# A change to a kernel

A Trainium2 kernel in raw Bass. Each change is traced through the code before it is run; then its result is given, and at the end why.

## The inputs

From the reference program:

~~~python
kernel_name = 'mk_decoder_preln_d1_seqx_r4_f9e012'
~~~

The reference program's inputs, by name, type and shape:

~~~text
x: float32 [1, 2048, 256]
ctx_1024: float32 [1, 1601, 256]
mask_BxSxS2_bf1: bool [1, 2048, 1601]
L0_attn_Wq: float32 [256, 256]
L0_attn_bq: float32 [256]
L0_attn_Wv: float32 [256, 256]
L0_attn_bv: float32 [256]
L0_attn_anomaly_matrix: float32 [256, 256]
L0_xattn_Wq: float32 [256, 256]
L0_xattn_Wkv: float32 [256, 512]
L0_xattn_Wo: float32 [256, 256]
L0_ffn_W1: float32 [4, 256, 1024]
L0_ffn_b1: float32 [4, 1024]
L0_ffn_W2: float32 [4, 1024, 256]
L0_ffn_b2: float32 [4, 256]
L0_ffn_Wg: float32 [256, 4]
L0_ffn_bg: float32 [4]
~~~

## The kernel

This version passes the check below. Parts that the changes do not touch are left out, as marked.

~~~python
# ... lines 1 to 4 stand in the diff
ALU = mybir.AluOpType
ACT = mybir.ActivationFunctionType
AX = mybir.AxisListType
F32 = mybir.dt.float32
F32R = mybir.dt.float32r
F16 = mybir.dt.float16
BF16 = mybir.dt.bfloat16
U8 = mybir.dt.uint8
I32 = mybir.dt.int32
U32 = mybir.dt.uint32
P = 128
N = 2048
D = 256
C = D // P
T = N // P
M = 1601
H = 4
HD = D // H
KB = 402
MP = 4 * KB
MC = -(-M // P)
MLAST = M - (MC - 1) * P
NB = N // 512
E = 4
# ... lines 29 to 32 left out
MAX_CAP = 3.0e38
MASKED = 3.4e38
REGION = N + P
SPARE = E * REGION
REC = D + 4
# ... lines 38 to 59 stand in the diff
def emit(nc, io, ctx):
    def sb(name, shape, dt, on=None):
        return (on or ctx).enter_context(nc.sbuf_tensor(name, shape, dt))
    def sem(name):
        return ctx.enter_context(nc.semaphore(name))
    u_dram = nc.dram_tensor("u_dram", [T, P, 2 * C, P], F32, kind="Internal").ap()
    rows_dram = nc.dram_tensor("rows_dram", [XROWS, REC], F32, kind="Internal").ap()
    scores = ctx.enter_context(nc.psum_tensor("scores", [P, 4, 512], F32))
    flip = ctx.enter_context(nc.psum_tensor("flip", [P, 3, 512], F32))
    self_out = flip[:, 2, :]
    cross_out = ctx.enter_context(nc.psum_tensor("cross_out", [P, 512], F32))
    ident = sb("ident", [P, P], F32)
# ... lines 72 to 77 left out
    expert_w = sb("expert_w", [P, E], F32)
# ... lines 79 to 84 stand in the diff
    wo_cross = sb("wo_cross", [P, 2, C, D], F32R)
# ... lines 86 to 104 left out
    rows = sb("rows", [P, RING, REC], F32, ffn)
# ... lines 106 to 114 left out
    rs_f = sb("rs_f", [P, 2], F32, ffn)
# ... lines 116 to 122 stand in the diff
    biases_loaded = sem("biases_loaded")
    pro = ExitStack()
    w_raw = sb("w_raw", [P, 3, C, D], F32, pro)
# ... lines 126 to 129 left out
    v_tmp = sb("v_tmp", [P, 2, D], F32, pro)
# ... lines 131 to 139 left out
    bv_row = sb("bv_row", [P, D], F32, pro)
# ... lines 141 to 153 left out
    loop = ExitStack()
# ... lines 155 to 161 stand in the diff
    ps_cross = sb("ps_cross", [P, 4, 2, 512], F16, loop)
    x1 = sb("x1", [P, D], F32, loop)
    x1_old = sb("x1_old", [P, D], F32, loop)
    xn = sb("xn", [P, D], F32, loop)
    xt = sb("xt", [P, 2, C, P], F32R, loop)
    qs = sb("qs", [P, H, 2, HD], F32R, loop)
    qt = sb("qt", [P, H, P], F32R, loop)
    o_tile = sb("o_tile", [P, H, HD], F32, loop)
    ot = sb("ot", [P, 2, C, P], F32R, loop)
    xn3 = sb("xn3", [P, D], F32, loop)
    x3t = sb("x3t", [P, C, P], F32, loop)
    bs1 = sb("bs1", [P, 6], F32, loop)
# ... lines 174 to 179 left out
    smax = sb("smax", [P, NB], F32, loop)
    sneg = sb("sneg", [P, 1], F32, loop)
    sden = sb("sden", [P, 2], F32, loop)
    ssum = sb("ssum", [P, 1], F32, loop)
    scoef = sb("scoef", [P, 2], F32, loop)
# ... lines 185 to 187 left out
    logits = sb("logits", [P, E], F32, loop)
# ... lines 189 to 191 left out
    rank_e = sb("rank_e", [P, E], F32, loop)
    record = sb("record", [P, REC], F32, loop)
    pads = sb("pads", [P, REC], F32, loop)
    dest = sb("dest", [P, 1], F32, loop)
# ... lines 196 to 201 stand in the diff
    rows_scaled = sem("rows_scaled")
# ... lines 203 to 216 left out
    pro_v_hi = sem("pro_v_hi")
    pro_v_lo = sem("pro_v_lo")
# ... lines 219 to 232 left out
    norm_step = sem("norm_step")
# ... lines 234 to 238 left out
    x_loaded = sem("x_loaded")
    mask_loaded = sem("mask_loaded")
    scores_ready = sem("scores_ready")
    max_part = sem("max_part")
# ... lines 243 to 249 stand in the diff
    norm_ready = sem("norm_ready")
    coef_step = sem("coef_step")
    x1_ready = sem("x1_ready")
    stats1 = sem("stats1")
    rstd1 = sem("rstd1")
    xn_ready = sem("xn_ready")
    xn_flipped = sem("xn_flipped")
    xt_hi = sem("xt_hi")
    xt_lo = sem("xt_lo")
    q_ready = sem("q_ready")
    qs_hi = sem("qs_hi")
    qs_lo = sem("qs_lo")
    q_flipped = sem("q_flipped")
    qt_ready = sem("qt_ready")
# ... lines 264 to 267 left out
    cross_exp_ready = sem("cross_exp_ready")
    cross_flipped = sem("cross_flipped")
    cross_p_hi = sem("cross_p_hi")
    cross_p_lo = sem("cross_p_lo")
    cross_p_used = sem("cross_p_used")
    o_summed = sem("o_summed")
    o_step = sem("o_step")
    o_ready = sem("o_ready")
    o_flipped = sem("o_flipped")
    ot_hi = sem("ot_hi")
    ot_lo = sem("ot_lo")
    wo_ready = sem("wo_ready")
    x2_ready = sem("x2_ready")
    x1_copied = sem("x1_copied")
# ... lines 282 to 286 left out
    xn3_ready = sem("xn3_ready")
    x3_flipped = sem("x3_flipped")
    x3t_ready = sem("x3t_ready")
    gate_ready = sem("gate_ready")
    logits_ready = sem("logits_ready")
    gate_step = sem("gate_step")
    onehot_ready = sem("onehot_ready")
    rank_ready = sem("rank_ready")
    rank_added = sem("rank_added")
    rank_used = sem("rank_used")
# ... lines 297 to 330 left out
    f_y = sem("f_y")
# ... lines 332 to 344 stand in the diff
            body(j, j)
# ... lines 346 to 358 left out
    def _(sp):
# ... lines 360 to 399 left out
        def body(j, k):
            if 1 <= k <= T - 1:
                sp.wait_ge(bias_ready, j)
                loads_m(j)
# ... lines 404 to 409 stand in the diff
        sp.wait_ge(x1_ready, T)
# ... lines 411 to 444 left out
    def _(pool):
        pool.memset(ident[:, :], 0.0).then_inc(constants_set, 1)
        pool.memset(below[:, :], 1.0).then_inc(constants_set, 1)
# ... lines 448 to 453 stand in the diff
                  allow_small_or_imprecise_dtypes=True).then_inc(constants_set, 1)
        pool.iota(seen[:, :], pattern=[[REGION, E]], base=0, channel_multiplier=0,
                  allow_small_or_imprecise_dtypes=True).then_inc(constants_set, 1)
# ... lines 457 to 472 left out
        pool.wait_ge(constants_set, CONSTANTS)
        for g in range(4):
            cols = slice(4 * g, 4 * g + 4)
# ... lines 476 to 481 stand in the diff
        pool.memset(mask_bias[:, M:MP], PAD_BIAS).then_inc(padding_set, 1)
# ... lines 483 to 560 left out
    def _(pe):
        def three(out, lhs, rhs, first=True, last=True):
            n = 0
            for c in range(C):
                for a, b in ((0, 0), (0, 1), (1, 0)):
                    mm = pe.matmul(out, lhs(a, c), rhs(b, c), start=(n == 0 and first), stop=(n == 3 * C - 1 and last))
                    n += 1
            return mm
# ... lines 569 to 627 left out
        def self_scores(j, k, n):
            if n == 0:
                pe.wait_ge(u_loaded, 16 * (j + 1))
            if k >= 2:
                pe.wait_ge(cross_max_half if n < 2 else cross_max_ready, 4 * (j - 1))
            elif k == 1:
# ... lines 634 to 653 stand in the diff
            if h == 0 and half == 0:
                pe.wait_ge(qt_ready, j)
            if h == 0 and k < T:
                pe.wait_ge(self_exp, 2 * j + half + 1)
            if h > 0 or k >= T:
                pe.wait_ge(cross_max_ready if half else cross_max_half, 4 * (j - 1) + h)
            for n in (2 * half, 2 * half + 1):
                for part in range(2):
                    mm = pe.matmul(scores[:, n, 0:KB], qt[:, h, :], keys_cross[:, part, h, n * KB:(n + 1) * KB],
# ... lines 663 to 681 stand in the diff
                          vals_cross[0:rows, m, h, :, :], start=(m == 0), stop=False, skip_group_check=True)
# ... lines 683 to 691 stand in the diff
                    tr = pe.transpose(out[:, c * P:(c + 1) * P], src[:, c * P:(c + 1) * P], ident[:, :])
                return tr
            return work
        def flip_queries(out):
            for h in range(H):
                tr = pe.transpose(out[:, h * P:(h + 1) * P], qs[:, h, :, :].bitcast(F32), ident[:, :])
            return tr
        def gate(out):
            for c in range(C):
                mm = pe.matmul(out[:, 0:E], x3t[:, c, :], wg[:, c, :], start=(c == 0), stop=(c == C - 1))
            return mm
        def rank(out):
            pe.matmul(out[:, 0:E], below[:, :], onehot16[:, :], start=True, stop=True)
            return pe.matmul(out[:, E:2 * E], ones[:, :], onehot16[:, :], start=True, stop=True)
        def body(j, k):
            a, b, c = k < T, 1 <= k <= T, k >= 2
# ... lines 708 to 866 stand in the diff
        def flip_x(b, k):
            pe.wait_ge(f_xn, b + 1)
            for c in range(C):
                tr = pe.transpose(self_out[:, c * P:(c + 1) * P], xn_f[:, c * P:(c + 1) * P], ident[:, :])
# ... lines 871 to 906 left out
    def _(act):
        def copy(out, in_, **kw):
            return act.activation(out, in_, ACT.Copy, **kw)
# ... lines 910 to 929 left out
        for g in range(GROUPS):
# ... lines 931 to 934 left out
            if g < GROUPS - 1:
# ... lines 936 to 942 stand in the diff
                for dup in range(2):
                    copy(wk_dup[:, 0, :, :, dup, :], w2_raw[:, 0, :, :].rearrange("p c (h d) -> p c h d", h=H)).then_inc(cross_w_hi, 1)
                for n, w in ((1, wv_cross), (2, wq_cross), (3, wo_cross)):
                    copy(w[:, 0, :, :], w2_raw[:, n, :, :]).then_inc(cross_w_hi, 1)
# ... lines 947 to 968 left out
        def weights_hi(n):
            e = n % E
            act.wait_ge(w_loaded[n % 2], 16 * (n // 2 + 1))
            if n < E:
                copy(w1s[:, 0, :, e * DF:(e + 1) * DF], w_stage[:, n % 2, :].rearrange("p (c n) -> p c n", c=C)).then_inc(w_hi, 1)
            else:
# ... lines 975 to 995 stand in the diff
                act.activation(barrier[:, 1:2], ident[:, 0:1], ACT.Gelu).then_inc(gelu_table, 1)
            if c:
# ... lines 998 to 1004 stand in the diff
                weights_hi(0)
            if b:
# ... lines 1007 to 1020 stand in the diff
            if c:
                cross_hi(j, k, 3, 1)
                cross_hi(j, k, 3, 2)
# ... lines 1024 to 1045 stand in the diff
                cross_hi(j, k, 0, 0)
                cross_exp(j, k, 0, 1)
                cross_exp(j, k, 1, 0)
                cross_hi(j, k, 0, 1)
                cross_hi(j, k, 0, 2)
                cross_hi(j, k, 0, 3)
            if k == T:
                weights_hi(2)
            if b:
                cross_exp(j, k, 1, 1)
                cross_hi(j, k, 1, 0)
                cross_hi(j, k, 1, 1)
            if c:
# ... lines 1059 to 1065 stand in the diff
                cross_hi(j, k, 1, 3)
            if k == T:
                weights_hi(3)
            if b:
                cross_hi(j, k, 2, 0)
                cross_exp(j, k, 2, 1)
                cross_hi(j, k, 2, 1)
                cross_exp(j, k, 3, 0)
                cross_exp(j, k, 3, 1)
        def self_exps(j, k, half):
# ... lines 1076 to 1083 stand in the diff
                           accum_out=sden[:, half:half + 1]).then_inc(self_exp, 1)
        def cross_exp(j, k, h, half):
            if half == 0:
# ... lines 1087 to 1121 left out
    def _(dve):
        def low(out, full, hi):
            return dve.tensor_tensor(out, full, hi, ALU.subtract)
# ... lines 1125 to 1162 left out
        for n in range(3):
            if n == 1:
                scale_rows(0)
            dve.wait_ge(self_w_hi, n + 1)
# ... lines 1167 to 1175 stand in the diff
                cols = slice(g * 512, (g + 1) * 512)
                dve.scalar_tensor_tensor(out=keys_self[:, 1, o, cols], in0=scores[:, o, :], scalar=bq_col[:, o:o + 1],
                                         in1=keys_self[:, 0, o, cols].bitcast(F32), op0=ALU.add,
                                         op1=ALU.subtract).then_inc(pro_q_lo, 1)
# ... lines 1180 to 1183 left out
            for n in range(4):
                dve.wait_ge(pro_v_ready, 4 * g + n - n % 2 + 2)
                if 4 * g + n >= 2:
                    dve.wait_ge(pro_v_hi, 4 * g + n - 1)
                    dve.wait_ge(pro_v_lo, 4 * g + n - 1)
                dve.tensor_tensor(v_tmp[:, n % 2, :], scores[:, 2 + n // 2, (n % 2) * D:(n % 2 + 1) * D], bv_row[:, :],
                                  ALU.add).then_inc(pro_v_biased, 1)
                if n % 2:
# ... lines 1192 to 1199 stand in the diff
            if g == 0:
# ... lines 1201 to 1215 left out
        for g in range(4):
            for h in range(H):
# ... lines 1218 to 1232 left out
                if g >= 2:
                    for m in value_chunks(H * (g - 2) + h):
                        dve.wait_ge(cross_v_hi, m + 1)
                        dve.wait_ge(v_scale_step, 4)
# ... lines 1237 to 1242 stand in the diff
        dve.wait_ge(prologue_done, 3)
        def weights_lo(n, part=None):
# ... lines 1245 to 1248 left out
            else:
                w, cols, ch = w2s, slice(e * D, (e + 1) * D), FC
            at = slice(0, ch) if part is None else slice(part * ch // 2, (part + 1) * ch // 2)
            op = low(w[:, 1, at, cols], w_stage[:, n % 2, :].rearrange("p (c n) -> p c n", c=ch)[:, at, :],
                     w[:, 0, at, cols].bitcast(F32))
# ... lines 1254 to 1268 stand in the diff
        def cross_max(j, k, h, half):
            dve.wait_ge(cross_scores_ready, 8 * (j - 1) + 2 * h + half + 1)
            if half == 0:
# ... lines 1272 to 1283 left out
        def body(j, k):
# ... lines 1285 to 1289 left out
            if c:
# ... lines 1291 to 1297 stand in the diff
                part_max(j, k, 2)
            if c:
                cross_lo(j, k, 2, 3)
            if k == T:
# ... lines 1302 to 1313 stand in the diff
                dve.wait_ge(o_step, 3 * (j - 1) - 2)
                dve.reciprocal(xcoef[:, 0, :], xcoef[:, 2, :]).then_inc(o_step, 1)
# ... lines 1316 to 1328 left out
            if a:
# ... lines 1330 to 1337 stand in the diff
                                  AX.X, ALU.add).then_inc(o_summed, 1)
                dve.wait_ge(o_step, 3 * (j - 1))
                dve.wait_ge(o_summed, j - 1)
                dve.tensor_tensor(o_tile[:, :, :], o_tile[:, :, :],
# ... lines 1342 to 1352 stand in the diff
            if a:
                dve.wait_ge(self_exp, 2 * j + 2)
                dve.tensor_tensor(ssum[:, :], sden[:, 0:1], sden[:, 1:2], ALU.add).then_inc(sum_ready, 1)
                dve.wait_ge(sum_ready, j + 1)
                dve.reciprocal(scoef[:, 0:1], ssum[:, :]).then_inc(coef_step, 1)
                dve.wait_ge(coef_step, 2 * j + 1)
                dve.wait_ge(norm_ready, j + 1)
                dve.tensor_tensor(scoef[:, 1:2], scoef[:, 0:1], norm_col[:, :], ALU.mult).then_inc(coef_step, 1)
            if b:
                cross_max(j, k, 1, 1)
# ... lines 1363 to 1369 stand in the diff
                dve.bn_aggr(mv3[:, :], bs3[:, :]).wait_op(constants_set, CONSTANTS, "sem-ge").then_inc(mean3, 1)
                dve.wait_ge(mean3, j - 1)
                dve.tensor_scalar(rs3[:, 0:1], mv3[:, 1:2], EPS, None, ALU.add).then_inc(stats3, 1)
            if k == T + 1:
# ... lines 1374 to 1387 stand in the diff
                                  ALU.mult).then_inc(xn3_ready, 1)
# ... lines 1389 to 1397 stand in the diff
                cross_lo(j, k, 0, 3)
            if k == T:
                weights_lo(2)
# ... lines 1401 to 1412 stand in the diff
                cross_max(j, k, 3, 0)
                cross_lo(j, k, 1, 3)
# ... lines 1415 to 1443 left out
        def gates(j, k, part):
            def after(n):
# ... lines 1446 to 1452 stand in the diff
                after(1)
                dve.scalar_tensor_tensor(out=gsc[:, 1, :], in0=logits[:, :], scalar=gsc[:, 0, 0:1], in1=expert_w[:, :],
                                         op0=ALU.is_equal, op1=ALU.mult).then_inc(gate_step, 1)
                after(2)
                dve.tensor_reduce(gsc[:, 2, 0:1], gsc[:, 1, :], AX.X, ALU.max).then_inc(gate_step, 1)
            else:
# ... lines 1459 to 1465 left out
                if k > 2:
                    dve.wait_ge(rank_ready, j - 2)
# ... lines 1468 to 1476 stand in the diff
            dve.wait_ge(dest_step, j - 1)
# ... lines 1478 to 1609 left out
~~~

## The check

Each version is built for the chip and then run in the instruction-level simulator with its race detector on. The run must end, and the outputs must be finite and agree with the reference within bounds. A version can fail by a data race, a semaphore race, a deadlock, NaN or inf, wrong values, a read of memory that it has not written, or a refusal by the build. The simulator fills memory that was never written with NaN and refuses most reads of bytes that still belong to an earlier tile.

## Change 1, to the kernel above

~~~diff
--- before.py
+++ after.py
@@ -1,4 +1,5 @@
 from contextlib import ExitStack
+import math
 import numpy as np
 import concourse.bass as bass
 from concourse import mybir
@@ -38,22 +39,18 @@
 BLOCKS = T + E - 1
 XROWS = SPARE + E * P
 V_TOP = 4096.0
+SELF_V_TOP = 32768.0
+SELF_P_TOP = 16384.0
 XHALF = 2 * 512
 RING = 4
 NOBODY = 65536.0
 NG = -(-MC // 4)
 XG = [range(4 * g, min(4 * g + 4, MC)) for g in range(NG)]
-BANKS = {("x", 2, 2): 0, ("x", 2, 3): 1, ("xn",): 2, ("x", 3, 0): 0, ("xq",): 2, ("qs",): 2,
-         ("x", 3, 1): 1, ("x", 3, 2): 2, ("s", 0): 0, ("x", 3, 3): 1, ("s", 1): 2, ("s", 2): 0,
-         ("sum",): 2, ("s", 3): 0, ("o",): 1, ("x", 0, 0): 0, ("wo",): 1, ("x", 0, 1): 1,
-         ("x", 0, 2): 0, ("x", 0, 3): 2, ("x", 1, 0): 1, ("x", 1, 1): 0, ("x3",): 2, ("x", 1, 2): 1,
-         ("gate",): 2, ("x", 1, 3): 0, ("x", 2, 0): 1, ("x", 2, 1): 2, ("rank",): 0}
-def stage_of(use):
-    if use[0] in ("s", "sum"):
-        return 0
-    if use[0] in ("xn", "xq", "qs") or (use[0] == "x" and (use[1] < 2 or use[1:] in ((2, 0), (2, 1)))):
-        return 1
-    return 2
+def cross_bank(h, g):
+    return (NG * h + g) % 2
+SMALL = 2
+def group_of(j, h, g):
+    return 16 * (j - (2 if h == 3 or h == 2 and g >= 2 else 1)) + NG * h + g
 def build(nc, io):
     with ExitStack() as ctx:
         emit(nc, io, ctx)
@@ -79,6 +76,9 @@
     seen = sb("seen", [P, E], F32)
     norms = sb("norms", [P, T], F32)
     v_scale = sb("v_scale", [P, 2], F32)
+    self_v = sb("self_v", [P, 5], F32)
+    shift = sb("shift", [P, NB], F32)
+    no_max = sb("no_max", [P, NB], F32)
     bg_row = sb("bg_row", [P, E], F32)
     wg = sb("wg", [P, C, E], F32)
     wq_cross = sb("wq_cross", [P, 2, C, D], F32R)
@@ -116,7 +116,9 @@
     ffn.close()
     keep = ctx.enter_context(ExitStack())
     keys_self = sb("keys_self", [P, 2, C, N], F32R, keep)
-    vals_self = sb("vals_self", [P, T, 2, D], F32R, keep)
+    vals_self = sb("vals_self", [P, T, 2, D], F16, keep)
+    self_p = sb("self_p", [P, 2, N], F16, keep)
+    self_pt = sb("self_pt", [P, 2, T, P], F16, keep)
     constants_set = sem("constants_set")
     s_wload = [sem(f"s_wload{i}") for i in range(8)]
     x_rows_loaded = [sem(f"x_rows_loaded{g}") for g in range(4)]
@@ -155,7 +157,6 @@
     u_tile = sb("u_tile", [P, 2 * C, P], F32R, loop)
     x_tile = sb("x_tile", [P, D], F32, loop)
     exp_self = sb("exp_self", [P, N], F32, loop)
-    ps_self = sb("ps_self", [P, 4, 2, 512], F32R, loop)
     mask_tile = sb("mask_tile", [P, M], U8, loop)
     mask_bias = sb("mask_bias", [P, MP], BF16, loop)
     exp_cross = sb("exp_cross", [P, 2, MP], F32, loop)
@@ -196,6 +197,9 @@
     dest_i = sb("dest_i", [P, 1], U32, loop)
     loop.close()
     self_w_loaded = sem("self_w_loaded")
+    self_v_part = sem("self_v_part")
+    self_v_top = sem("self_v_top")
+    self_v_step = sem("self_v_step")
     pro_stats = sem("pro_stats")
     pro_powers = sem("pro_powers")
     pro_var_ready = sem("pro_var_ready")
@@ -243,7 +247,7 @@
     self_max = sem("self_max")
     self_exp = sem("self_exp")
     sum_ready = sem("sum_ready")
-    self_flipped = sem("self_flipped")
+    self_turned = sem("self_turned")
     self_p_hi = sem("self_p_hi")
     self_p_lo = sem("self_p_lo")
     self_p_used = sem("self_p_used")
@@ -332,13 +336,11 @@
     f_base = sem("f_base")
     f_out = sem("f_out")
     f_stored = sem("f_stored")
-    def bank(use):
-        return BANKS[use]
     GROUPS = N // 512
     def value_chunks(n):
         return range(MC * n // (2 * H), MC * (n + 1) // (2 * H))
     block = ctx.enter_context(nc.Block())
-    CONSTANTS = 15
+    CONSTANTS = 16
     MIDDLE = 5
     def run_pipeline(eng, body):
         for j in (0, 1, 2):
@@ -404,6 +406,17 @@
             if k < T - 1:
                 sp.wait_ge(scores_ready, 4 * j + 4)
                 loads_a(j + 1)
+            if k < T:
+                for half in range(2):
+                    at = slice(half * N // 2, (half + 1) * N // 2)
+                    to = slice(half * T // 2, (half + 1) * T // 2)
+                    sp.wait_ge(self_p_hi, 2 * j + half + 1)
+                    if k >= 1:
+                        sp.wait_ge(self_p_used, 2 * j)
+                    sp.dma_start_transpose(out=self_pt[:, 0, to, :], in_=self_p[:, 0, at]).then_inc(self_turned, 16)
+                    sp.wait_ge(self_p_lo, 2 * j + half + 1)
+                    sp.dma_start_transpose(out=self_pt[:, 1, to, :], in_=self_p[:, 1, at]).then_inc(self_turned, 16)
+            if k < T - 1:
                 sp.wait_ge(x1_ready, j + 1)
                 loads_x(j + 1)
         run_pipeline(sp, body)
@@ -448,6 +461,7 @@
         pool.memset(ones[:, :], 1.0).then_inc(constants_set, 1)
         pool.memset(minus_half[:, :], -0.5).then_inc(constants_set, 1)
         pool.memset(plus_half[:, :], 0.5).then_inc(constants_set, 1)
+        pool.memset(shift[:, :], -math.log(SELF_P_TOP)).then_inc(constants_set, 1)
         pool.iota(token[:, :], pattern=[[0, 1]], base=0, channel_multiplier=1,
                   allow_small_or_imprecise_dtypes=True).then_inc(constants_set, 1)
         pool.iota(expert_w[:, :], pattern=[[-1, E]], base=E, channel_multiplier=0,
@@ -476,6 +490,9 @@
             pool.wait_ge(pro_var_ready, g + 1)
             pool.tensor_tensor(rstd_pro[:, cols], var_eps[:, cols], minus_half[:, cols], ALU.pow).then_inc(pro_powers, 1)
             pool.tensor_tensor(std_pro[:, cols], mv_pro[:, cols, 1], plus_half[:, cols], ALU.pow).then_inc(pro_powers, 1)
+            if g == 0:
+                pool.wait_ge(self_v_part, 1)
+                pool.partition_all_reduce(self_v[:, 1:2], self_v[:, 0:1], P, bass.bass_isa.ReduceOp.max).then_inc(self_v_top, 1)
         pool.wait_ge(v_max_part, 4)
         pool.partition_all_reduce(v_max[:, 1, :], v_max[:, 0, :], P, bass.bass_isa.ReduceOp.max).then_inc(v_pool_step, 1)
         pool.wait_ge(prologue_done, 3)
@@ -634,20 +651,11 @@
                 pe.wait_ge(self_exp, 1 + n // 2)
             three(scores[:, n, :], lambda a, c: u_tile[:, a * C + c, :],
                   lambda b, c: keys_self[:, b, c, n * 512:(n + 1) * 512]).then_inc(scores_ready, 1)
-        def self_flip(j, k, g):
-            use = ("s", g)
-            if g % 2 == 0:
-                pe.wait_ge(self_exp, 2 * j + g // 2 + 1)
-            for n in range(4):
-                m = 4 * g + n
-                tr = pe.transpose(flip[:, bank(use), n * P:(n + 1) * P], exp_self[:, m * P:(m + 1) * P], ident[:, :])
-            tr.then_inc(self_flipped, 1)
-        def self_values(j, k, g):
-            pe.wait_ge(self_p_lo, 4 * j + g + 1)
-            for n in range(4):
-                m = 4 * g + n
+        def self_values(j, k, half):
+            pe.wait_ge(self_turned, 64 * j + 32 * half + 32)
+            for m in range(half * T // 2, (half + 1) * T // 2):
                 for a, b in ((0, 0), (0, 1), (1, 0)):
-                    mm = pe.matmul(self_out[:, 0:D], ps_self[:, g, a, n * P:(n + 1) * P], vals_self[:, m, b, :],
+                    mm = pe.matmul(self_out[:, 0:D], self_pt[:, a, m, :], vals_self[:, m, b, :],
                                    start=(m == 0 and a == 0 and b == 0), stop=(m == T - 1 and a == 1))
             mm.then_inc(self_p_used, 1)
         def cross_scores(j, k, h, half):
@@ -663,19 +671,20 @@
                                    start=(part == 0), stop=(part == 1))
             mm.then_inc(cross_scores_ready, 1)
         def cross_flip(j, k, h, g):
-            use = ("x", h, g)
-            t = j - stage_of(use)
+            n = group_of(j, h, g)
             if g % 2 == 0:
-                pe.wait_ge(cross_exp_ready, 8 * t + 2 * h + g // 2 + 1)
+                pe.wait_ge(cross_exp_ready, n // 2 + 1)
+            if not (k == 1 and h == 0 and g < 2):
+                pe.wait_ge(cross_p_lo, n - 1)
             for n, m in enumerate(XG[g]):
                 rows = P if m < MC - 1 else MLAST
-                tr = pe.transpose(flip[0:rows, bank(use), n * P:(n + 1) * P], exp_cross[:, h % 2, m * P:m * P + rows], ident[:, :])
+                tr = pe.transpose(flip[0:rows, cross_bank(h, g), n * P:(n + 1) * P], exp_cross[:, h % 2, m * P:m * P + rows], ident[:, :])
             tr.then_inc(cross_flipped, 1)
         def cross_values(j, k, h, g):
-            t = j - (2 if (h, g) in ((2, 0), (2, 1)) else stage_of(("x", h, g)))
-            pe.wait_ge(cross_p_lo, 16 * t + 4 * h + g + 1)
+            at = group_of(j, h, g) + (0 if h != 2 or g >= 2 else -16)
+            pe.wait_ge(cross_p_lo, at + 1)
             if h == 0 and g == 0 and k >= 2:
-                pe.wait_ge(o_summed, t)
+                pe.wait_ge(o_summed, j - 1)
             for n, m in enumerate(XG[g]):
                 rows = P if m < MC - 1 else MLAST
                 pe.matmul(cross_out[:, h * P:(h + 1) * P], ps_cross[0:rows, g, 0, n * P:(n + 1) * P],
@@ -683,9 +692,9 @@
                 mm = pe.matmul(cross_out[:, h * P:h * P + HD], ps_cross[0:rows, g, 1, n * P:(n + 1) * P],
                                vals_cross[0:rows, m, h, 0, :], start=False, stop=(m == MC - 1), skip_group_check=True)
             mm.then_inc(cross_p_used, 1)
-        def small(use, j, k, ready, value, filled, work):
+        def small(ready, value, filled, work):
             pe.wait_ge(ready, value)
-            work(flip[:, bank(use), :]).then_inc(filled, 1)
+            work(flip[:, SMALL, :]).then_inc(filled, 1)
         def flip_row(src):
             def work(out):
                 for c in range(C):
@@ -708,159 +717,102 @@
             if a:
                 self_scores(j, k, 0)
             if c:
-                if k == 2:
-                    pe.wait_ge(cross_p_lo, 16 * j - 24)
-                else:
+                cross_flip(j, k, 2, 2)
+            if a:
+                self_scores(j, k, 1)
+            if c:
+                cross_flip(j, k, 2, 3)
+            if b:
+                if k > 2:
                     pe.wait_ge(rank_used, j - 2)
-                cross_flip(j, k, 2, 2)
-            if a:
-                self_scores(j, k, 1)
-            if c:
-                pe.wait_ge(cross_p_lo, 16 * j - 23)
-                cross_flip(j, k, 2, 3)
-            if b:
-                if k == 1:
-                    pe.wait_ge(x1_ready, j)
-                else:
-                    pe.wait_ge(cross_p_lo, 16 * j - 22)
-                small(("xn",), j, k, xn_ready, j, xn_flipped, flip_row(xn))
+                small(xn_ready, j, xn_flipped, flip_row(xn))
             if a:
                 self_scores(j, k, 2)
             if c:
-                pe.wait_ge(cross_p_lo, 16 * j - 21)
                 cross_flip(j, k, 3, 0)
             if b:
-                pe.wait_ge(xt_lo, j)
-                small(("xq",), j, k, xt_lo, j, q_ready,
+                small(xt_lo, j, q_ready,
                       lambda out: three(out[:, 0:D], lambda a, c: xt[:, a, c, :], lambda b, c: wq_cross[:, b, c, :]))
             if a:
                 self_scores(j, k, 3)
             if c:
                 cross_values(j, k, 2, 0)
-            if b:
-                pe.wait_ge(qs_lo, j)
-                small(("qs",), j, k, qs_lo, j, q_flipped, flip_queries)
-            if c:
                 cross_values(j, k, 2, 1)
+            if b:
+                small(qs_lo, j, q_flipped, flip_queries)
+            if c:
+                cross_flip(j, k, 3, 1)
                 cross_values(j, k, 2, 2)
+                cross_flip(j, k, 3, 2)
                 cross_values(j, k, 2, 3)
-                pe.wait_ge(cross_p_lo, 16 * j - 20)
-                cross_flip(j, k, 3, 1)
+                cross_values(j, k, 3, 0)
+            if b:
+                cross_scores(j, k, 0, 0)
+            if c:
+                cross_flip(j, k, 3, 3)
+                cross_values(j, k, 3, 1)
+            if b:
+                cross_scores(j, k, 0, 1)
+            if c:
+                cross_values(j, k, 3, 2)
+            if b:
+                cross_scores(j, k, 1, 0)
+            if c:
+                cross_values(j, k, 3, 3)
+            if b:
+                cross_flip(j, k, 0, 0)
+                cross_scores(j, k, 1, 1)
+            if c:
                 if k == T + 1:
-                    pe.wait_ge(cross_p_lo, 16 * j - 22)
-                else:
+                    pe.wait_ge(rank_used, j - 2)
+                small(o_ready, j - 1, o_flipped, flip_row(o_tile[:, :, :].rearrange("p h d -> p (h d)")))
+            if b:
+                cross_flip(j, k, 0, 1)
+                cross_values(j, k, 0, 0)
+            if c:
+                small(ot_lo, j - 1, wo_ready,
+                      lambda out: three(out[:, 0:D], lambda a, c: ot[:, a, c, :], lambda b, c: wo_cross[:, b, c, :]))
+            if b:
+                cross_flip(j, k, 0, 2)
+                cross_values(j, k, 0, 1)
+            if a:
+                if c:
+                    pe.wait_ge(x2_ready, j - 1)
+                elif b:
                     pe.wait_ge(qt_ready, j)
-                cross_flip(j, k, 3, 2)
-                cross_values(j, k, 3, 0)
-            if b:
-                cross_scores(j, k, 0, 0)
-            if a:
-                if k == 1:
-                    pe.wait_ge(self_p_lo, 4 * j)
-                elif k > 0:
-                    pe.wait_ge(cross_p_lo, 16 * j - 19)
-                self_flip(j, k, 0)
-            if c:
-                cross_values(j, k, 3, 1)
-                pe.wait_ge(cross_p_lo, 16 * j - 18)
-                cross_flip(j, k, 3, 3)
-            if a:
-                if k == 1:
-                    pe.wait_ge(qt_ready, j)
-                elif k > 0:
-                    pe.wait_ge(cross_p_lo, 16 * j - 17)
-                self_flip(j, k, 1)
-            if b:
-                cross_scores(j, k, 0, 1)
-            if c:
-                cross_values(j, k, 3, 2)
-            if a:
-                pe.wait_ge(self_p_lo, 4 * j + 1)
-                self_flip(j, k, 2)
-            if b:
-                cross_scores(j, k, 1, 0)
-            if c:
-                cross_values(j, k, 3, 3)
-            if a:
-                pe.wait_ge(self_p_lo, 4 * j + 2)
                 self_values(j, k, 0)
-                pe.wait_ge(self_p_lo, 4 * j + 3)
-                self_flip(j, k, 3)
-            if b:
-                cross_scores(j, k, 1, 1)
-            if c:
-                pe.wait_ge(cross_p_lo, 16 * j - 16)
-                small(("o",), j, k, o_ready, j - 1, o_flipped, flip_row(o_tile[:, :, :].rearrange("p h d -> p (h d)")))
-            if a:
-                self_values(j, k, 1)
-            if b:
-                if k == T:
-                    pe.wait_ge(cross_p_lo, 16 * j - 19)
-                else:
-                    pe.wait_ge(self_p_lo, 4 * j + 4)
-                cross_flip(j, k, 0, 0)
-            if c:
-                pe.wait_ge(ot_lo, j - 1)
-                small(("wo",), j, k, ot_lo, j - 1, wo_ready,
-                      lambda out: three(out[:, 0:D], lambda a, c: ot[:, a, c, :], lambda b, c: wo_cross[:, b, c, :]))
-            if a:
-                self_values(j, k, 2)
-                self_values(j, k, 3)
-            if b:
-                if k > 1:
-                    pe.wait_ge(x2_ready, j - 1)
-                cross_flip(j, k, 0, 1)
-                pe.wait_ge(cross_p_lo, 16 * j - 15)
-                cross_flip(j, k, 0, 2)
-                cross_values(j, k, 0, 0)
-                if k == T:
-                    pe.wait_ge(cross_p_lo, 16 * j - 17)
-                else:
-                    pe.wait_ge(x1_ready, j + 1)
+            if b:
                 cross_flip(j, k, 0, 3)
                 cross_scores(j, k, 2, 0)
-                cross_values(j, k, 0, 1)
-                pe.wait_ge(cross_p_lo, 16 * j - 14)
+                cross_values(j, k, 0, 2)
                 cross_flip(j, k, 1, 0)
-                pe.wait_ge(cross_p_lo, 16 * j - 13)
+            if a:
+                self_values(j, k, 1)
+            if b:
+                cross_values(j, k, 0, 3)
                 cross_flip(j, k, 1, 1)
-            if c:
-                if k == T + 1:
-                    pe.wait_ge(cross_p_lo, 16 * j - 17)
-                else:
-                    pe.wait_ge(cross_p_lo, 16 * j - 12)
-                small(("x3",), j, k, xn3_ready, j - 1, x3_flipped, flip_row(xn3))
-            if b:
                 cross_scores(j, k, 2, 1)
-                cross_values(j, k, 0, 2)
-                cross_values(j, k, 0, 3)
-                pe.wait_ge(cross_p_lo, 16 * j - 11)
+                cross_values(j, k, 1, 0)
                 cross_flip(j, k, 1, 2)
-            if c:
-                pe.wait_ge(x3t_ready, j - 1)
-                small(("gate",), j, k, x3t_ready, j - 1, gate_ready, gate)
-            if b:
-                cross_values(j, k, 1, 0)
+                cross_values(j, k, 1, 1)
+            if c:
+                if a:
+                    pe.wait_ge(x1_ready, j + 1)
+                small(xn3_ready, j - 1, x3_flipped, flip_row(xn3))
+            if b:
                 cross_scores(j, k, 3, 0)
-                pe.wait_ge(cross_p_lo, 16 * j - 10)
                 cross_flip(j, k, 1, 3)
-                cross_values(j, k, 1, 1)
-                pe.wait_ge(cross_p_lo, 16 * j - 9)
+            if c:
+                small(x3t_ready, j - 1, gate_ready, gate)
+            if b:
+                cross_values(j, k, 1, 2)
                 cross_flip(j, k, 2, 0)
                 cross_scores(j, k, 3, 1)
-                cross_values(j, k, 1, 2)
-                if k == 1:
-                    pe.wait_ge(cross_p_lo, 16 * j - 12)
-                else:
-                    pe.wait_ge(logits_ready, j - 1)
+                cross_values(j, k, 1, 3)
                 cross_flip(j, k, 2, 1)
-                cross_values(j, k, 1, 3)
-            if c:
-                if k == T + 1:
-                    pe.wait_ge(cross_p_lo, 16 * j - 19)
-                else:
-                    pe.wait_ge(cross_p_lo, 16 * j - 8)
-                small(("rank",), j, k, onehot_ready, j - 1, rank_ready, rank)
+            if c:
+                pe.wait_ge(logits_ready, j - 1)
+                small(onehot_ready, j - 1, rank_ready, rank)
         run_pipeline(pe, body)
         pe.wait_ge(x2_ready, T)
         pe.wait_ge(table_ready, 3)
@@ -936,7 +888,10 @@
                 xt_hi_pro(g + 1)
             for n in range(4):
                 act.wait_ge(pro_v_biased, 4 * g + n + 1)
-                copy(vals_self[:, 4 * g + n, 0, :], v_tmp[:, n % 2, :]).then_inc(pro_v_hi, 1)
+                if 4 * g + n == 0:
+                    act.wait_ge(self_v_step, 4)
+                act.activation(vals_self[:, 4 * g + n, 0, :], v_tmp[:, n % 2, :], ACT.Copy,
+                               scale=self_v[:, 4:5]).then_inc(pro_v_hi, 1)
             u_hi(g)
             if g == 0:
                 act.wait_ge(cross_w_loaded, 64)
@@ -975,21 +930,19 @@
                 act.wait_ge(cross_p_used, 16 * T)
                 copy(w2s[:, 0, :, e * D:(e + 1) * D], w_stage[:, n % 2, :].rearrange("p (c n) -> p c n", c=FC)).then_inc(w_hi, 1)
         def cross_hi(j, k, h, g):
-            use = ("x", h, g)
-            t = j - stage_of(use)
-            act.wait_ge(cross_flipped, 16 * t + 4 * h + g + 1)
-            if h + g + k > 3 + 0:
-                pass
+            n = group_of(j, h, g)
+            act.wait_ge(cross_flipped, n + 1)
             w = len(XG[g]) * P
             rows = P if g < NG - 1 else MLAST
             if not (k == 1 and h == 0):
-                act.wait_ge(cross_p_used, 16 * t + 4 * h + g - 3)
-            copy(ps_cross[0:rows, g, 0, 0:w], flip[0:rows, bank(use), 0:w]).then_inc(cross_p_hi, 1)
-        def self_hi(j, k, g):
-            act.wait_ge(self_flipped, 4 * j + g + 1)
+                act.wait_ge(cross_p_used, n - 3)
+            copy(ps_cross[0:rows, g, 0, 0:w], flip[0:rows, cross_bank(h, g), 0:w]).then_inc(cross_p_hi, 1)
+        def self_hi(j, k, half):
+            at = slice(half * N // 2, (half + 1) * N // 2)
+            act.wait_ge(self_exp, 2 * j + half + 1)
             if k >= 1:
-                act.wait_ge(self_p_used, 4 * j + g - 3)
-            copy(ps_self[:, g, 0, :], flip[:, bank(("s", g)), :]).then_inc(self_p_hi, 1)
+                act.wait_ge(self_turned, 64 * j)
+            copy(self_p[:, 0, at], exp_self[:, at]).then_inc(self_p_hi, 1)
         def body(j, k):
             a, b, c = k < T, 1 <= k <= T, k >= 2
             if k == T + 1:
@@ -998,7 +951,7 @@
                 cross_hi(j, k, 2, 2)
             if b:
                 act.wait_ge(xn_flipped, j)
-                copy(xt[:, 0, :, :], flip[:, bank(("xn",)), 0:D].rearrange("p (c s) -> p c s", c=C)).then_inc(xt_hi, 1)
+                copy(xt[:, 0, :, :], flip[:, SMALL, 0:D].rearrange("p (c s) -> p c s", c=C)).then_inc(xt_hi, 1)
             if c:
                 cross_hi(j, k, 2, 3)
             if k == T:
@@ -1007,14 +960,14 @@
                 act.wait_ge(q_ready, j)
                 if k >= 2:
                     act.wait_ge(q_flipped, j - 1)
-                copy(qs[:, :, 0, :], flip[:, bank(("xq",)), 0:D].rearrange("p (h d) -> p h d", h=H)).then_inc(qs_hi, 1)
+                copy(qs[:, :, 0, :], flip[:, SMALL, 0:D].rearrange("p (h d) -> p h d", h=H)).then_inc(qs_hi, 1)
             if c:
                 cross_hi(j, k, 3, 0)
             if b:
                 act.wait_ge(q_flipped, j)
                 if k >= 2:
                     act.wait_ge(cross_scores_ready, 8 * (j - 1))
-                act.activation(qt[:, :, :], flip[:, bank(("qs",)), :].rearrange("p (h s) -> p h s", h=H), ACT.Copy,
+                act.activation(qt[:, :, :], flip[:, SMALL, :].rearrange("p (h s) -> p h s", h=H), ACT.Copy,
                                scale=HD ** -0.5).then_inc(qt_ready, 1)
             if a:
                 self_exps(j, k, 0)
@@ -1024,22 +977,18 @@
             if a:
                 self_exps(j, k, 1)
                 self_hi(j, k, 0)
+                self_hi(j, k, 1)
             if c:
                 cross_hi(j, k, 3, 3)
             if k == T:
                 weights_hi(1)
             if k == T + 1:
                 weights_hi(4)
-            if a:
-                self_hi(j, k, 1)
-                self_hi(j, k, 2)
             if b:
                 cross_exp(j, k, 0, 0)
-            if a:
-                self_hi(j, k, 3)
             if c:
                 act.wait_ge(o_flipped, j - 1)
-                copy(ot[:, 0, :, :], flip[:, bank(("o",)), 0:D].rearrange("p (c s) -> p c s", c=C)).then_inc(ot_hi, 1)
+                copy(ot[:, 0, :, :], flip[:, SMALL, 0:D].rearrange("p (c s) -> p c s", c=C)).then_inc(ot_hi, 1)
             if k == T + 1:
                 weights_hi(5)
             if b:
@@ -1059,7 +1008,7 @@
                 act.wait_ge(x3_flipped, j - 1)
                 if k > 2:
                     act.wait_ge(gate_ready, j - 2)
-                copy(x3t[:, :, :], flip[:, bank(("x3",)), 0:D].rearrange("p (c s) -> p c s", c=C)).then_inc(x3t_ready, 1)
+                copy(x3t[:, :, :], flip[:, SMALL, 0:D].rearrange("p (c s) -> p c s", c=C)).then_inc(x3t_ready, 1)
             if b:
                 cross_hi(j, k, 1, 2)
                 cross_exp(j, k, 2, 0)
@@ -1076,8 +1025,8 @@
             if half == 0:
                 act.wait_ge(self_max, j + 1)
                 if k >= 1:
-                    act.wait_ge(self_p_used, 4 * j)
-                    act.wait_ge(x1_ready, j)
+                    act.wait_ge(self_p_lo, 2 * j)
+                    act.wait_ge(coef_step, 2 * j)
             banks = slice(half * NB // 2, (half + 1) * NB // 2)
             act.activation(exp_self[:, half * N // 2:(half + 1) * N // 2].rearrange("p (n s) -> p n s", n=NB // 2),
                            scores[:, banks, :], ACT.Exp, bias=sneg[:, 0:1],
@@ -1167,9 +1116,20 @@
             low(w_self[:, n, 1, :, :], w_raw[:, n, :, :], w_self[:, n, 0, :, :].bitcast(F32)).then_inc(self_w_lo, 1)
             if n == 1:
                 xt_lo_pro(0)
+                dve.tensor_reduce(self_v[:, 0:1], w_raw[:, 1, :, :], AX.XY, ALU.max,
+                                  apply_absolute_value=True).then_inc(self_v_part, 1)
                 statistics_pro(1)
         scale_rows(1)
         dve.wait_ge(biases_loaded, 64)
+        dve.tensor_reduce(self_v[:, 2:3], bv_row[:, :], AX.X, ALU.max, apply_absolute_value=True).then_inc(self_v_step, 1)
+        dve.wait_ge(self_v_top, 1)
+        dve.wait_ge(self_v_step, 1)
+        dve.scalar_tensor_tensor(out=self_v[:, 2:3], in0=self_v[:, 1:2], scalar=float(D) ** 0.5, in1=self_v[:, 2:3],
+                                 op0=ALU.mult, op1=ALU.add).then_inc(self_v_step, 1)
+        dve.wait_ge(self_v_step, 2)
+        dve.tensor_scalar(self_v[:, 3:4], self_v[:, 2:3], 1e-30, 1.0 / SELF_V_TOP, ALU.max, ALU.mult).then_inc(self_v_step, 1)
+        dve.wait_ge(self_v_step, 3)
+        dve.reciprocal(self_v[:, 4:5], self_v[:, 3:4]).then_inc(self_v_step, 1)
         for g in range(GROUPS):
             for o in range(C):
                 dve.wait_ge(pro_q_hi, C * g + o + 1)
@@ -1192,8 +1152,10 @@
                     for m in (n - 1, n):
                         dve.wait_ge(pro_v_hi, 4 * g + m + 1)
                         dve.wait_ge(pro_v_biased, 4 * g + m + 1)
-                        low(vals_self[:, 4 * g + m, 1, :], v_tmp[:, m % 2, :],
-                            vals_self[:, 4 * g + m, 0, :].bitcast(F32)).then_inc(pro_v_lo, 1)
+                        dve.wait_ge(self_v_step, 4)
+                        dve.scalar_tensor_tensor(out=vals_self[:, 4 * g + m, 1, :], in0=v_tmp[:, m % 2, :],
+                                                 scalar=self_v[:, 4:5], in1=vals_self[:, 4 * g + m, 0, :], op0=ALU.mult,
+                                                 op1=ALU.subtract).then_inc(pro_v_lo, 1)
             if g < GROUPS - 2:
                 scale_rows(g + 2)
             u_lo(g)
@@ -1237,6 +1199,9 @@
                         dve.scalar_tensor_tensor(out=vals_cross[:, m, :, 1, :], in0=v_f32[:, m, :].rearrange("p (h d) -> p h d", h=H),
                                                  scalar=v_scale[:, 0:1], in1=vals_cross[:, m, :, 0, :], op0=ALU.mult,
                                                  op1=ALU.subtract).then_inc(cross_v_lo, 1)
+        dve.wait_ge(norm_step, 16)
+        dve.tensor_scalar(norms[:, :], norms[:, :], self_v[:, 3:4], None, ALU.mult).then_inc(norm_step, 1)
+        dve.wait_ge(norm_step, 17)
         dve.wait_ge(cross_v_lo, MC)
         dve.wait_ge(cross_k_lo, 4 * H)
         dve.tensor_copy(barrier[:, 1:2], ident[:, 0:1]).then_inc(prologue_done, 2)
@@ -1254,15 +1219,16 @@
             if part != 0:
                 op.then_inc(w_lo, 1)
         def cross_lo(j, k, h, g):
-            use = ("x", h, g)
-            t = j - stage_of(use)
             w = len(XG[g]) * P
             rows = P if g < NG - 1 else MLAST
-            dve.wait_ge(cross_p_hi, 16 * t + 4 * h + g + 1)
-            low(ps_cross[0:rows, g, 1, 0:w], flip[0:rows, bank(use), 0:w], ps_cross[0:rows, g, 0, 0:w]).then_inc(cross_p_lo, 1)
-        def self_lo(j, k, g):
-            dve.wait_ge(self_p_hi, 4 * j + g + 1)
-            low(ps_self[:, g, 1, :], flip[:, bank(("s", g)), :], ps_self[:, g, 0, :].bitcast(F32)).then_inc(self_p_lo, 1)
+            dve.wait_ge(cross_p_hi, group_of(j, h, g) + 1)
+            low(ps_cross[0:rows, g, 1, 0:w], flip[0:rows, cross_bank(h, g), 0:w], ps_cross[0:rows, g, 0, 0:w]).then_inc(cross_p_lo, 1)
+        def self_lo(j, k, half):
+            at = slice(half * N // 2, (half + 1) * N // 2)
+            dve.wait_ge(self_p_hi, 2 * j + half + 1)
+            if k >= 1:
+                dve.wait_ge(self_turned, 64 * j)
+            low(self_p[:, 1, at], exp_self[:, at], self_p[:, 0, at]).then_inc(self_p_lo, 1)
         def part_max(j, k, n):
             dve.wait_ge(scores_ready, 4 * j + n + 1)
             dve.tensor_reduce(smax[:, n:n + 1], scores[:, n, :], AX.X, ALU.max).then_inc(max_part, 1)
@@ -1291,7 +1257,7 @@
                 cross_lo(j, k, 2, 2)
             if b:
                 dve.wait_ge(xt_hi, j)
-                low(xt[:, 1, :, :], flip[:, bank(("xn",)), 0:D].rearrange("p (c s) -> p c s", c=C),
+                low(xt[:, 1, :, :], flip[:, SMALL, 0:D].rearrange("p (c s) -> p c s", c=C),
                     xt[:, 0, :, :].bitcast(F32)).then_inc(xt_lo, 1)
             if a:
                 part_max(j, k, 1)
@@ -1302,12 +1268,13 @@
                 weights_lo(0)
             if b:
                 dve.wait_ge(qs_hi, j)
-                low(qs[:, :, 1, :], flip[:, bank(("xq",)), 0:D].rearrange("p (h d) -> p h d", h=H),
+                low(qs[:, :, 1, :], flip[:, SMALL, 0:D].rearrange("p (h d) -> p h d", h=H),
                     qs[:, :, 0, :].bitcast(F32)).then_inc(qs_lo, 1)
             if a:
                 part_max(j, k, 3)
                 dve.wait_ge(max_part, 4 * j + 4)
-                dve.tensor_reduce(sneg[:, 0:1], smax[:, :], AX.X, ALU.max, negate=True).then_inc(self_max, 1)
+                dve.tensor_tensor_reduce(no_max[:, :], smax[:, :], shift[:, :], -1.0, MAX_CAP, ALU.add, ALU.min,
+                                         sneg[:, 0:1]).then_inc(self_max, 1)
             if c:
                 dve.wait_ge(cross_exp_ready, 8 * (j - 1))
                 dve.tensor_tensor(xcoef[:, 2, :], xden[:, 0, :], xden[:, 1, :], ALU.add).then_inc(o_step, 1)
@@ -1330,8 +1297,6 @@
                 self_lo(j, k, 1)
             if b:
                 cross_max(j, k, 0, 1)
-            if a:
-                self_lo(j, k, 2)
             if c:
                 dve.wait_ge(cross_p_used, 16 * (j - 1))
                 dve.tensor_reduce(o_tile[:, :, :], cross_out[:, :].rearrange("p (h two d) -> p h d two", h=H, two=2),
@@ -1342,11 +1307,9 @@
                                   xcoef[:, 1, :].unsqueeze(2).broadcast_to([P, H, HD]), ALU.mult).then_inc(o_ready, 1)
             if b:
                 cross_max(j, k, 1, 0)
-            if a:
-                self_lo(j, k, 3)
             if c:
                 dve.wait_ge(ot_hi, j - 1)
-                low(ot[:, 1, :, :], flip[:, bank(("o",)), 0:D].rearrange("p (c s) -> p c s", c=C),
+                low(ot[:, 1, :, :], flip[:, SMALL, 0:D].rearrange("p (c s) -> p c s", c=C),
                     ot[:, 0, :, :].bitcast(F32)).then_inc(ot_lo, 1)
             if k == T + 1:
                 weights_lo(4, 0)
@@ -1363,7 +1326,7 @@
             if c:
                 dve.wait_ge(wo_ready, j - 1)
                 dve.wait_ge(record_filled, j - 1)
-                dve.tensor_tensor(record[:, 0:D], flip[:, bank(("wo",)), 0:D], record[:, 0:D], ALU.add).then_inc(x2_ready, 1)
+                dve.tensor_tensor(record[:, 0:D], flip[:, SMALL, 0:D], record[:, 0:D], ALU.add).then_inc(x2_ready, 1)
                 dve.wait_ge(x2_ready, j - 1)
                 dve.bn_stats(bs3[:, :], record[:, 0:D]).then_inc(stats3, 1)
                 dve.wait_ge(stats3, 2 * (j - 1) - 1)
@@ -1374,14 +1337,6 @@
                 weights_lo(4, 1)
             if b:
                 cross_lo(j, k, 0, 0)
-            if a:
-                dve.wait_ge(coef_step, 2 * j + 2)
-                dve.wait_ge(self_p_used, 4 * j + 4)
-                dve.wait_ge(x_loaded, 16 * (j + 1))
-                if k >= 1:
-                    dve.wait_ge(x1_copied, j)
-                dve.scalar_tensor_tensor(out=x1[:, :], in0=self_out[:, 0:D], scalar=scoef[:, 1:2], in1=x_tile[:, :],
-                                         op0=ALU.mult, op1=ALU.add).then_inc(x1_ready, 1)
             if c:
                 dve.wait_ge(rstd3, j - 1)
                 dve.tensor_scalar(xn3[:, :], record[:, 0:D], mv3[:, 0:1], rs3[:, 1:2], ALU.subtract,
@@ -1389,9 +1344,6 @@
             if k == T + 1:
                 weights_lo(5, 0)
                 weights_lo(5, 1)
-            if a:
-                dve.wait_ge(x1_ready, j + 1)
-                dve.bn_stats(bs1[:, :], x1[:, :]).then_inc(stats1, 1)
             if b:
                 cross_lo(j, k, 0, 1)
                 cross_lo(j, k, 0, 2)
@@ -1401,12 +1353,24 @@
             if b:
                 cross_max(j, k, 2, 0)
                 cross_lo(j, k, 1, 0)
+            if a:
+                dve.wait_ge(coef_step, 2 * j + 2)
+                dve.wait_ge(self_p_used, 2 * j + 2)
+                dve.wait_ge(x_loaded, 16 * (j + 1))
+                if k >= 1:
+                    dve.wait_ge(x1_copied, j)
+                dve.scalar_tensor_tensor(out=x1[:, :], in0=self_out[:, 0:D], scalar=scoef[:, 1:2], in1=x_tile[:, :],
+                                         op0=ALU.mult, op1=ALU.add).then_inc(x1_ready, 1)
+            if b:
+                cross_lo(j, k, 1, 1)
                 cross_max(j, k, 2, 1)
-                cross_lo(j, k, 1, 1)
+            if a:
+                dve.wait_ge(x1_ready, j + 1)
+                dve.bn_stats(bs1[:, :], x1[:, :]).then_inc(stats1, 1)
+            if b:
+                cross_lo(j, k, 1, 2)
             if c:
                 gates(j, k, 0)
-            if b:
-                cross_lo(j, k, 1, 2)
             if c:
                 gates(j, k, 1)
             if b:
@@ -1446,7 +1410,7 @@
                 dve.wait_ge(gate_step, 6 * (j - 2) + n)
             if part == 0:
                 dve.wait_ge(gate_ready, j - 1)
-                dve.tensor_tensor(logits[:, :], flip[:, bank(("gate",)), 0:E], bg_row[:, :], ALU.add).then_inc(logits_ready, 1)
+                dve.tensor_tensor(logits[:, :], flip[:, SMALL, 0:E], bg_row[:, :], ALU.add).then_inc(logits_ready, 1)
                 dve.wait_ge(logits_ready, j - 1)
                 dve.tensor_reduce(gsc[:, 0, 0:1], logits[:, :], AX.X, ALU.max).then_inc(gate_step, 1)
             elif part == 1:
@@ -1468,9 +1432,9 @@
                 dve.tensor_copy(onehot16[:, :], onehot[:, :]).then_inc(onehot_ready, 1)
         def ranks(j, k):
             dve.wait_ge(rank_ready, j - 1)
-            dve.tensor_tensor(rank_e[:, :], flip[:, bank(("rank",)), 0:E], seen[:, :], ALU.add).then_inc(rank_added, 1)
+            dve.tensor_tensor(rank_e[:, :], flip[:, SMALL, 0:E], seen[:, :], ALU.add).then_inc(rank_added, 1)
             dve.wait_ge(rank_added, j - 1)
-            dve.tensor_tensor(seen[:, :], flip[:, bank(("rank",)), E:2 * E], seen[:, :], ALU.add).then_inc(rank_used, 1)
+            dve.tensor_tensor(seen[:, :], flip[:, SMALL, E:2 * E], seen[:, :], ALU.add).then_inc(rank_used, 1)
         def destination(j, k):
             dve.tensor_tensor_reduce(gsc[:, 5, :], rank_e[:, :], onehot[:, :], 1.0, 0.0, ALU.mult, ALU.add,
                                      dest[:, 0:1]).then_inc(dest_step, 1)
~~~

### Trace

1. Hunks in order.
- Imports and constants: `math`, `SELF_V_TOP`, `SELF_P_TOP`. The `BANKS` table gives way to `cross_bank`, `SMALL = 2` and `group_of`.
- Buffers: adds `self_v`, `shift`, `no_max`, `self_p` and `self_pt`; `vals_self` becomes F16 and `ps_self` goes.
- Semaphores: adds `self_v_part`, `self_v_top`, `self_v_step`; `self_turned` replaces `self_flipped`; `CONSTANTS` becomes 16.
- SP: four transposing DMAs per trip, two per half, each adding 16 to `self_turned`.
- Pool: memset of `shift` and a `partition_all_reduce` over `self_v`.
- PE: `self_flip` goes, `self_values` works by halves, cross flips alternate between banks 0 and 1, small work uses bank 2, and the body is reordered.
- ACT: scaled `vals_self` high part, `self_hi` by halves, bank names.
- DVE: `self_v` chain, scaled low part, `norms` rescale, new `sneg`, `self_lo` by halves, the `x1` block later.

2. Constants. One memset of `shift` is added with `.then_inc(constants_set, 1)`, and `CONSTANTS` goes 15 to 16. The counts agree.

3. `self_v` chain. Column 0 is written by the DVE reduce (`self_v_part`). Column 1 comes from Pool (`self_v_top`) after `pool.wait_ge(self_v_part, 1)`. Columns 2, 3 and 4 follow through `self_v_step` 1 to 4. ACT waits `self_v_step` 4 before its first use of column 4. Could Pool stall on `pro_var_ready` before serving it? Its wait sits inside g = 0, after `pro_var_ready` 1. DVE's wait for `self_v_top` comes after `statistics_pro(1)` and `scale_rows(1)`, whose needs stand in left-out lines. No cycle shows in print.

4. Cross groups. MC = 13 and NG = 4, so `group_of` gives 16t + 4h + g, and the bank is that number's parity. A flip of group n waits `cross_p_lo >= n - 1`, meaning group n-2 has been read by DVE, and DVE itself waited for ACT's copy. This closes reuse of banks 0 and 1. Group 0 and group 1 at k = 1 skip the wait and find the banks free of loop work. ACT's `cross_p_used, n - 3` covers the `ps_cross` slot of group n-4.

5. Bank 2, shared by small work and `self_out`. xn, then q (`xt_lo`), then the query flips (`qs_lo`), then o: for k up to T, `cross_scores(j, k, 0, 0)` has waited `qt_ready`. Next is wo (`ot_lo`), then the self values (`x2_ready, j - 1`, or `qt_ready` at k = 1), then x3 (`x1_ready, j + 1`), gate (`x3t_ready`), rank (`logits_ready`). The next trip's xn waits `rank_used, j - 2`. Each overwrite has a wait behind the previous reader.

6. `self_turned`. PE waits `64 * j + 32 * half + 32`. At j = 0, half 0, it wants 32. SP issues transposes 3 and 4 after `self_p_hi` 2 and `self_p_lo` 2, with no wait on the completion of transposes 1 and 2. The Trainium skill's DMA page states that completion is not FIFO per issuing engine, and that two DMAs in flight on one semaphore can fill each other's count. So the value 32 could be met by increments of later transposes. This is a possible fault, dependent on overlap and on how the detector orders one queue.

7. PE order against DVE order, one trip at a time. Could the reordered values deadlock? At j = k = 1, `c` is false: no wo exists, DVE skips the `wo_ready` block and reaches `cross_lo(j, k, 0, 0)`. PE's `cross_values(1, 1, 0, 0)` waits `cross_p_lo >= 1`, which is met.

8. At j = k = 2 all of a, b, c hold. DVE groups done so far: k = 1 gives groups 0 to 9 (10 increments), then (2,2) to (3,3) of the same tile bring `cross_p_lo` to 16. PE reaches, after the o flip:
`cross_flip(j, k, 0, 1)`, `cross_values(j, k, 0, 0)`, and only then `small(ot_lo, j - 1, wo_ready, ...)`.
`cross_values` has `at = 16`, so it executes `pe.wait_ge(cross_p_lo, 17)`. The 17th increment is DVE's `cross_lo(2, 2, 0, 0)`.

9. Where does DVE issue it? After `cross_max(j, k, 1, 1)`, its order is `if c: dve.wait_ge(wo_ready, j - 1)`, the `x2_ready` add, the statistics, and then `if b: cross_lo(j, k, 0, 0)`. With j = 2 it waits `wo_ready >= 1`. The only increment of `wo_ready` is PE's small wo, behind the wait for 17. PE waits on DVE and DVE waits on PE.

10. Is there any way out? Another call of `cross_lo` for (0,0) in left-out DVE lines would add a second increment per trip and break the count of 16 per tile, which other waits use. No other engine increments `wo_ready`. In the removed order wo stood after `cross_flip(j, k, 0, 0)` and well before `cross_values(j, k, 0, 0)`, so the cycle was absent. Both streams execute waits in program order, so no timing avoids it.

11. Do earlier links hold, so that PE does get there? Group 12's flip needs `cross_p_lo` 11, and its ACT copy needs `cross_p_used` 9, from `cross_values(j, k, 2, 0)`, issued just after. Values (3,3) bring `cross_p_used` to 16, so `o_summed` and `o_ready` follow and the o flip runs. `cross_flip(0,1)`, group 17, needs `cross_p_lo` 16, which holds. PE then arrives at the closed cycle.

12. Remaining places. In `self_hi`, `act.wait_ge(self_turned, 64 * j)` is a full count of earlier trips. `self_lo` has the same wait. `exp_self` reuse waits `self_p_lo, 2 * j`, and DVE's low part follows ACT's high part. `sneg` is -max + log(16384) by way of `shift`, which is finite.

13. Weighing. The `self_turned` count is a possible semaphore race. The cycle between `cross_p_lo` 17 and `wo_ready` 1 at k = 2 is certain on every schedule, so the forecast is a deadlock in the third trip.

Verdict before the run: it deadlocks (chance of passing: 4 in 100).

### Result

The version failed with a semaphore race.

~~~text
SemaphoreRace: PE (I-1321) waits for semaphore $165 self_turned >= 32, which can be met by SP (I-95) (incremented it to 16), SP (I-97) (incremented it to 32) and also by SP (I-99) (incremented it to 48), SP (I-101) (incremented it to 64): on hardware the wait may pass after either.
~~~

## Trying a fix

Step 6 found it: PE's wait for `self_turned` 32 can be filled by I-99 and I-101, issued while I-95 and I-97 fly. SP must wait out half 0 first, which needs no new semaphore. Steps 8 and 9's cycle is mended too: `cross_values(j, k, 0, 0)` moves behind wo.

~~~diff
--- before.py
+++ after.py
@@ -411,4 +411,6 @@
                     at = slice(half * N // 2, (half + 1) * N // 2)
                     to = slice(half * T // 2, (half + 1) * T // 2)
+                    if half == 1:
+                        sp.wait_ge(self_turned, 64 * j + 32)
                     sp.wait_ge(self_p_hi, 2 * j + half + 1)
                     if k >= 1:
@@ -769,5 +771,4 @@
             if b:
                 cross_flip(j, k, 0, 1)
-                cross_values(j, k, 0, 0)
             if c:
                 small(ot_lo, j - 1, wo_ready,
@@ -775,4 +776,5 @@
             if b:
                 cross_flip(j, k, 0, 2)
+                cross_values(j, k, 0, 0)
                 cross_values(j, k, 0, 1)
             if a:
~~~

Half 1's increments now follow the two that PE counts; the next trip's follow `self_p_used`. With wo ahead of the wait for 17, DVE passes `wo_ready` and issues `cross_lo(j, k, 0, 0)`. ACT's `cross_p_used` wait for group 18 is 15, already met, so the move closes no new cycle. Remaining risk: left-out DVE lines, the scale argument behind `sneg`, and the `norm_step` counts could hide another fault. Chance of passing: 74 in 100.

The patched version failed with a data race.

~~~text
RaceCondition: Single-core race (core 0)
READ(mask_bias) without proper synchronization with prior op WRITE(w_stage) that updates w_loaded_odd to 16, but this READ only waited on w_loaded_odd >= 0. The prior op is SDMA packets on HWDGE queue of SP (qSPDynamicHW) engines 0,1,2,3,4,5,6,7,8,9,10,11,12,13,14,15 (#136 on engine 0).
Prior Instruction I-208 :  SP DMACopy out=[dt.float32@w_stage_set+2048:[[4096, 128], [1024, 2], [1, 1024]]] in=[dt.float32@W1_set+262144:[[1024, 128], [131072, 2], [1, 1024]]] queue=qSPDynamicHW mode=Copy oob_is_err=True cce_op=AluOpType.bypass single_packet=False ant_dge_precooked=True  update:S[w_loaded_odd]+=16
[cut]
~~~

### A second try, on top of the first

The `self_turned` race no longer shows; an address overlap that it hid does. I-208 writes the second slot of `w_stage` on bytes from which `mask_bias` is still read. `w_stage` belongs to the `ffn` stack, closed before `keep` and `loop` reuse its space. `keep` holds its size: `vals_self` goes from 32768 to 16384 bytes per partition, `self_p` and `self_pt` add 8192 each. But deleting `ps_self` (4 * 2 * 512 * 4 = 16384) moves `mask_tile`, `mask_bias` and all later `loop` buffers down. The weight load likely waits for `x1_ready` T, which frees the self buffers but not the mask. A repair must keep the mask off `w_stage`; holding the 16384 bytes restores every later address, whereas a longer wait would undo the overlap of the load.

~~~diff
--- before.py
+++ after.py
@@ -158,4 +158,5 @@
     x_tile = sb("x_tile", [P, D], F32, loop)
     exp_self = sb("exp_self", [P, N], F32, loop)
+    sb("stage_room", [P, 4, 2, 512], F32, loop)
     mask_tile = sb("mask_tile", [P, M], U8, loop)
     mask_bias = sb("mask_bias", [P, MP], BF16, loop)
~~~

With 16384 bytes held after `exp_self`, the loop buffers again stand against `ffn` as in the passing version, so `w_stage` can meet only buffers free by then. The small `self_v`, `shift` and `no_max` shift both stacks alike and add under 200 bytes to the peak, which should fit. `self_p` and `self_pt` lie where `vals_self` did and are finished before `x1_ready` T. Left-out waits or a further fault in later trips remain the risk. Chance of passing: 77 in 100.

The patched version passed the check.

The pass bears out three edits together, not each alone, and nothing ran on a chip. SP's wait cures the count but adds more order than needed: second-half transposes no longer overlap the first pair. "SP must wait out half 0 first" is too strong; a semaphore per half would do. That `w_stage` lies in `ffn` and when its load starts were guesses at left-out lines. `stage_room` cures the overlap but gives up the freed 16384 bytes.

## Why change 1 failed

The message states the rule for the first fault, and the Trainium skill's DMA page agrees: completion is not FIFO per issuing engine, and DMAs in flight on one semaphore can fill each other's count. Before the change PE's `self_values` waited on `self_p_lo`, which DVE alone raised, in order, with no DMA among its increments.

The second fault has another rule. Buffers of a closed stack share bytes with those allocated later, so the waits of the `w_stage` load protect only the buffers that lie under it. The 16384 bytes of `ps_self` had kept the mask away from it.

The cycle of steps 8 to 10 follows from two streams that each wait before they signal. It was mended before any run could reach it.

A chip would be harmed by the first fault too: PE could read `self_pt` tiles of the first half before they have landed (not run).

The trace in hindsight. Step 6 found the first fault with the right number, 32, but left it as "a possible fault, dependent on overlap and on how the detector orders one queue". The page it cited already denies that order, and SP's printed waits contain no completion wait, so the question could be closed there. Step 13 then ranked a cycle in the third trip above a race whose wait runs in trip 0; by the order in which faults are met, the race comes first.

Step 1 noted that `ps_self` goes, and no step asked what its removal does to the addresses of the buffers after it. The size was in print, the position of `w_stage` was not, so the printed lines allowed a warning but no proof.

Step 12 called `shift` finite without naming what orders Pool's memset before DVE's read, but the printed lines do order it: Pool passes `pool.wait_ge(constants_set, CONSTANTS)` before it increments `self_v_top`, and DVE waits for `self_v_top` 1 in the prologue.

To carry over. When several DMAs share a semaphore and a wait asks for a count below the total that may be in flight, check that each increment it does not count is ordered after the wait, or after the increments that the wait counts; issue order on SP gives neither. Rank such a race by the trip in which its wait first runs. When a buffer is removed from a stack that reuses another's space, ask which later buffers move and what is written under them.
